# A change to a kernel

A Trainium2 kernel in raw Bass. Each change is traced through the code before it is run; then its result is given, and at the end why.

## The inputs

The reference program's inputs, by name, type and shape:

~~~text
x: float32 [16, 256, 256]
cond_1024: float32 [16, 256]
L0_cond_Wk: float32 [256, 768]
L0_cond_Wr: float32 [256, 768]
L0_ffn_Wg: float32 [8, 256]
L0_ffn_W1: float32 [8, 256, 1024]
L0_ffn_b1: float32 [8, 1024]
L0_ffn_W2: float32 [8, 1024, 256]
L0_ffn_b2: float32 [8, 256]
L1_cond_conv_b: float32 [256]
L1_cond_Wp: float32 [256, 128]
L1_cond_bp: float32 [128]
L1_cond_Ws: float32 [256, 64]
L1_cond_bs: float32 [64]
L1_cond_A_log: float32 [64]
L1_cond_dt_log: float32 [64]
L1_cond_Wo: float32 [64, 256]
L1_cond_bo: float32 [256]
L1_ffn_wqkv: float32 [2, 256, 1536]
L1_ffn_q_scale: float32 [2, 64]
L1_ffn_k_scale: float32 [2, 64]
L1_ffn_wo: float32 [2, 512, 256]
L1_ffn_ln_g: float32 [2, 256]
L1_ffn_ln_b: float32 [2, 256]
L1_ffn_w1: float32 [2, 256, 1364]
L1_ffn_b1: float32 [2, 1364]
L1_ffn_w2: float32 [2, 682, 256]
L1_ffn_b2: float32 [2, 256]
~~~

## The kernel

This version passes the check below. Parts that the changes do not touch are left out, as marked.

~~~python
import numpy as np
import concourse.bass as bass
from concourse import mybir
from concourse.alu_op_type import AluOpType as ALU
from contextlib import ExitStack
ACT = mybir.ActivationFunctionType
# ... lines 7 to 12 stand in the diff
L = 256
D = 256
T = B * L
P = 128
KD = D // P
def gated_recurrence(nc, ctx, mem, A):
    G = 3 * D
    W_SCALE = 256.0
    xt, hst = mem["xt"], mem["hst"]
    sb = lambda n, s, d: ctx.enter_context(nc.sbuf_tensor(n, s, d))
    pb = lambda n, s: ctx.enter_context(nc.psum_tensor(n, s, F32))
    sem = lambda n: ctx.enter_context(nc.semaphore(n))
    wk32 = sb("wk32", [P, KD, G], F32)
    wr32 = sb("wr32", [P, KD, G], F32)
    wk = [sb("wk_hi", [P, KD, G], F16), sb("wk_lo", [P, KD, G], F16)]
    wr = [sb("wr_hi", [P, KD, G], F16), sb("wr_lo", [P, KD, G], F16)]
    xs = [[sb(f"xs_{h}{p}", [P, KD, B], F16) for h in ("hi", "lo")] for p in range(2)]
    x_now = [sb(f"x_now{p}", [P, KD, B], F32) for p in range(2)]
    hh = [[sb(f"h_{h}{p}", [P, KD, B], F16) for h in ("hi", "lo")] for p in range(2)]
# ... lines 32 to 44 left out
    w_scaled, w_hi, w_split = sem("w_scaled"), sem("w_hi"), sem("w_split")
# ... lines 46 to 74 left out
    def _(pool):
        pool.memset(zero[:, :], 0.0).then_inc(zero_ready, 1)
        pool.wait_ge(zero_ready, 1)
        def split_x(i, t_off, first=False):
# ... lines 79 to 86 left out
            nc.gpsimd.tensor_tensor(xs[par][1][:, :, :], x_now[par][:, :, :], xs[par][0][:, :, :],
                                    ALU.subtract).then_inc(x_split, 1)
        def store_h(i, t):
            pool.wait_ge(h_full_ready, U * i + t + 1)
            nc.gpsimd.tensor_copy(hst[:, :, bass.ds(i * (U * B) + t * B, B)], hf[t % 2][:, :, :]).then_inc(h_stored, 1)
# ... lines 92 to 105 left out
    def _(pe):
# ... lines 107 to 128 left out
        pe.wait_ge(w_split, 2)
# ... lines 130 to 152 left out
    def _(dve):
        dve.wait_ge(w_loaded, 32)
        for n, (w, sc) in enumerate([(wr32, 0.25), (wk32, 0.5)]):
            nc.vector.tensor_scalar(w[:, :, 0:2 * D], w[:, :, 0:2 * D], sc * W_SCALE, None, ALU.mult).then_inc(w_scaled, 1)
            nc.vector.tensor_scalar(w[:, :, 2 * D:G], w[:, :, 2 * D:G], 2 * sc * W_SCALE, None, ALU.mult).then_inc(w_scaled, 1)
            dve.wait_ge(w_scaled, 2 * n + 2)
            wp = (wr, wk)[n]
            nc.vector.tensor_copy(wp[0][:, :, :], w[:, :, :]).then_inc(w_hi, 1)
            dve.wait_ge(w_hi, n + 1)
            nc.vector.tensor_tensor(wp[1][:, :, :], w[:, :, :], wp[0][:, :, :], ALU.subtract).then_inc(w_split, 1)
        dve.wait_ge(c_loaded, 16)
        nc.vector.tensor_scalar(cell[:, :, :], cnd[:, :, :], 2.0, None, ALU.mult).then_inc(cell_ready, 1)
# ... lines 165 to 167 left out
        nc.vector.tensor_tensor(hh[1][1][:, :, :], cell[:, :, :], hh[1][0][:, :, :], ALU.subtract).then_inc(h_split, 1)
        def step(i, t):
# ... lines 170 to 172 left out
            nc.vector.scalar_tensor_tensor(fresh[:, :, :], t_fg[:, 0:2, :], 1.0, t_fg[:, 2:4, :],
                                           ALU.subtract, ALU.mult).then_inc(kept, 1)
            dve.wait_ge(kept, t1)
            nc.vector.scalar_tensor_tensor(cell[:, :, :], keep[:, :, :], 0.5, fresh[:, :, :],
                                           ALU.mult, ALU.subtract).then_inc(cell_ready, 1)
            dve.wait_ge(tc_ready, t1)
            nc.vector.scalar_tensor_tensor(hh[par][0][:, :, :], t_o[:, :, :], 1.0, t_c[:, :, :],
                                           ALU.add, ALU.mult).then_inc(h_hi_ready, 1)
            dve.wait_ge(h_stored, t1)
            nc.vector.scalar_tensor_tensor(hf[par][:, :, :], t_o[:, :, :], 1.0, t_c[:, :, :],
                                           ALU.add, ALU.mult).then_inc(h_full_ready, 1)
            dve.wait_ge(h_full_ready, t1)
            nc.vector.tensor_tensor(hh[par][1][:, :, :], hf[par][:, :, :], hh[par][0][:, :, :],
                                    ALU.subtract).then_inc(h_split, 1)
        dve.sem_inc(h_stored, 2)
# ... lines 188 to 190 left out
E = 8
TOP = 2
HID = 1024
KH = HID // P
CAP = int(round(TOP * T * 1.05 / E))
CHUNK = 360
SUB = CHUNK // 3
CPE = -(-CAP // CHUNK)
STRIDE = CPE * CHUNK
NSLOTS = E * STRIDE
NT = T // P
TT = P // B
DROPPED = 4.0 * NSLOTS
def route(nc, ctx, mem, A):
    sb = lambda n, s, d=F32: ctx.enter_context(nc.sbuf_tensor(n, s, d))
    pb = lambda n, s: ctx.enter_context(nc.psum_tensor(n, s, F32))
    sem = lambda n: ctx.enter_context(nc.semaphore(n))
# ... lines 208 to 271 left out
    def _(dve):
# ... lines 273 to 277 left out
        V = nc.vector
# ... lines 279 to 282 left out
        V.tensor_tensor(dl[:, :, :], lg[:, :, :], over(m1[:, :]), ALU.subtract).then_inc(logit_sub, 1)
# ... lines 284 to 286 left out
        then(V.tensor_tensor(g[:, :, :], ex[:, :, :], over(rs[:, :]), ALU.mult))
        cur = g
        for k in range(TOP):
            then(V.tensor_reduce(gk[:, k, :], cur[:, :, :], AX.X, ALU.max))
            then(V.tensor_tensor(eq[:, :, :], cur[:, :, :], over(gk[:, k, :]), ALU.is_equal))
            then(V.scalar_tensor_tensor(cand[:, :, :], eq[:, :, :], -float(E), iota[:, :, :], ALU.mult, ALU.add))
# ... lines 293 to 296 left out
            if k == 0:
                then(V.scalar_tensor_tensor(rest[:, :, :], eq[:, :, :], -2.0, g[:, :, :], ALU.mult, ALU.add))
# ... lines 299 to 304 left out
        then(V.tensor_tensor_scan(flat(scan[:, :, :]), flat(keepcol[:, :, :]), flat(p_same[:, :, :]), 0.0, ALU.mult, ALU.add))
# ... lines 306 to 311 left out
        then(V.tensor_tensor(cv, cv, bv.unsqueeze(2).broadcast_to([P, E * TOP, NT]), ALU.add))
        then(V.tensor_tensor(cv, cv, hv, ALU.mult))
# ... lines 314 to 316 left out
        then(V.tensor_tensor(cw[:, :, :], gk[:, :, :], fits[:, :, :], ALU.mult))
        then(V.tensor_scalar(off[:, :, :], pos[:, :, :], float(CAP - 1), None, ALU.min))
        then(V.scalar_tensor_tensor(sl[:, :, :], idx[:, :, :], float(STRIDE), off[:, :, :], ALU.mult, ALU.add))
        then(V.tensor_scalar(miss[:, :, :], fits[:, :, :], -DROPPED, DROPPED, ALU.mult, ALU.add))
        then(V.tensor_tensor(miss[:, :, :], miss[:, :, :], sl[:, :, :], ALU.add))
        V.tensor_copy(get[:, :, :], sl[:, :, :]).then_inc(put_ready, 1)
        V.tensor_copy(put[:, :, :], miss[:, :, :]).then_inc(put_ready, 1)
    @blk.gpsimd
    def _(pool):
        pool.wait_ge(put_ready, 2)
        pool.wait_ge(rows_ready, NT)
        for n in range(NT):
            for k in range(TOP):
                nc.gpsimd.indirect_dma_start(slots, bass.IndirectOffsetOnAxis(put[:, k, n:n + 1], 0), rows[:, n, :], None,
                                             bounds_check=NSLOTS - 1, oob_is_err=False).then_inc(scattered, 16)
        pool.wait_ge(scattered, 16 * NT * TOP)
def experts(nc, ctx, mem, A):
    sb = lambda n, s, d=F32: ctx.enter_context(nc.sbuf_tensor(n, s, d))
# ... lines 335 to 380 stand in the diff
            pe.wait_ge(r_in[c % 3], 16 * ((CB // 3) * i + c // 3 + 1))
            for s in range(3):
                for k in range(KD):
                    last = nc.tensor.transpose(p_t[:, k, s * SUB:(s + 1) * SUB], rin[c % 3][:, s, k * P:(k + 1) * P], ident[0:SUB, 0:SUB])
# ... lines 385 to 456 stand in the diff
LP = L + PAD
def combine(nc, ctx, mem, A):
    sb = lambda n, s, d=F32: ctx.enter_context(nc.sbuf_tensor(n, s, d))
    sem = lambda n: ctx.enter_context(nc.semaphore(n))
    ident, ydram, x1, get, cw = mem["ident"], mem["ydram"], mem["x1"], mem["get"], mem["cw"]
    NB = 4
    yk = [[sb(f"yk{k}_{q}", [P, D]) for q in range(NB)] for k in range(TOP)]
    xr = [sb(f"xr{q}", [P, D]) for q in range(NB)]
    half = [sb(f"half{q}", [P, D]) for q in range(2)]
    whole = [sb(f"whole{q}", [P, D]) for q in range(2)]
    p_x = [ctx.enter_context(nc.psum_tensor(f"p_x{q}", [P, KD, P], F32)) for q in range(4)]
    gathered = [sem(f"gathered{q}") for q in range(NB)]
    x_rows = [sem(f"x_rows{q}") for q in range(NB)]
# ... lines 470 to 472 left out
    def _(pool):
        for k in range(KD):
            pool.memset(x1[:, k, :, 0:PAD], 0.0).then_inc(padded, 1)
        for n in range(NT):
            if n >= NB:
                pool.wait_ge(whole_ready, n - NB + 1)
            for k in range(TOP):
                nc.gpsimd.indirect_dma_start(yk[k][n % NB][:, :], None, ydram, bass.IndirectOffsetOnAxis(get[:, k, n:n + 1], 0),
# ... lines 481 to 488 left out
    def _(dve):
        for n in range(NT):
# ... lines 491 to 493 left out
            nc.vector.scalar_tensor_tensor(half[n % 2][:, :], yk[0][q][:, :], cw[:, 0, n:n + 1], xr[q][:, :],
                                           ALU.mult, ALU.add).then_inc(half_ready, 1)
# ... lines 496 to 498 left out
            nc.vector.scalar_tensor_tensor(whole[n % 2][:, :], yk[1][q][:, :], cw[:, 1, n:n + 1], half[n % 2][:, :],
                                           ALU.mult, ALU.add).then_inc(whole_ready, 1)
# ... lines 501 to 519 left out
PAIR = 2
# ... lines 521 to 523 left out
def state_scan(nc, ctx, mem, A):
    sb = lambda n, s, d=F32: ctx.enter_context(nc.sbuf_tensor(n, s, d))
    pb = lambda n, s: ctx.enter_context(nc.psum_tensor(n, s, F32))
    sem = lambda n: ctx.enter_context(nc.semaphore(n))
# ... lines 528 to 570 left out
    def _(act):
# ... lines 572 to 576 left out
        act.activation(sp_l[:, :], sp_e[:, :], ACT.Ln, bias=1.0).then_inc(sp_step, 1)
        act.wait_ge(bias_ready, 1)
        def body(i, q):
            n = 2 * i + q
            act.wait_ge(bc_sum, n + 1)
            act.wait_ge(yy_ready, n + 1)
            nc.scalar.activation(zz[q][:, :], p_bc[q][0:NS, :], ACT.Identity, bias=bias[0:NS, :]).then_inc(z_ready, 1)
            nc.scalar.activation(ct[q][:, :], p_bc[q][NS:P, :], ACT.Tanh, bias=bias[NS:P, :]).then_inc(ct_ready, 1)
            act.wait_ge(z_ready, n + 1)
            nc.scalar.activation(az[:, :], zz[q][:, :], ACT.Abs).then_inc(abs_ready, 1)
            act.wait_ge(abs_ready, n + 1)
            nc.scalar.activation(ez[:, :], az[:, :], ACT.Exp, scale=-1.0).then_inc(exp_ready, 1)
            act.wait_ge(exp_ready, n + 1)
            nc.scalar.activation(lz[q][:, :], ez[:, :], ACT.Ln, bias=1.0).then_inc(ln_ready, 1)
            act.wait_ge(u_sum, n + 1)
            nc.scalar.activation(uu[q][:, :], p_u[q][:, :], ACT.Identity, bias=bs[:, :]).then_inc(u_ready, 1)
        def out(i, q):
            n = 2 * i + q
            for m in range(KD):
                act.wait_ge(x2_sum, 2 * n + m + 2)
                nc.scalar.activation(x2[:, m, bass.ds(n * PAIR, PAIR), 1:LX], p_2[m][:, :, :],
                                     ACT.Identity, bias=bo[:, m:m + 1]).then_inc(x2_ready, 1)
# ... lines 599 to 603 left out
    def _(dve):
        V = nc.vector
        dve.wait_ge(loaded, 16 * LOADS)
        for k in range(TAPS):
            V.tensor_scalar(wpk[:, k, :], wp[:, 1, :], cnd[:, 1, k:k + 1], None, ALU.mult).then_inc(setup, 1)
# ... lines 609 to 614 left out
        V.tensor_scalar(prod[:, :], sp_v[:, 0:1], sp_v[:, 1:2], -1.0, ALU.mult, ALU.mult).then_inc(setup, 1)
# ... lines 616 to 618 left out
        V.tensor_scalar(decay[:, :], decay[:, :], prod[:, 0:1], None, ALU.mult).then_inc(setup, 1)
        dve.wait_ge(bias_sum, 1)
        V.tensor_tensor(bias[:, :], p_b[:, :], bp[:, :], ALU.add).then_inc(bias_ready, 1)
        def convolve(i, q):
            n = 2 * i + q
            for k in range(TAPS):
                a = acc[k % 2]
                if k < 2:
                    if k == 0:
                        V.tensor_scalar(a[0][:, :, :], tap(0, i * 2 + q, k), cnd[:, 0, k:k + 1], cb[:, 0:1], ALU.mult, ALU.add).then_inc(part, 1)
                    else:
                        V.tensor_scalar(a[0][:, :, :], tap(0, i * 2 + q, k), cnd[:, 0, k:k + 1], None, ALU.mult).then_inc(part, 1)
                else:
                    dve.wait_ge(part, TAPS * n + k - 1)
                    V.scalar_tensor_tensor(a[(k // 2) % 2][:, :, :], tap(0, i * 2 + q, k), cnd[:, 0, k:k + 1],
                                           a[1 - (k // 2) % 2][:, :, :], ALU.mult, ALU.add).then_inc(part, 1)
# ... lines 635 to 637 left out
        def step(i, q):
# ... lines 639 to 646 left out
            V.scalar_tensor_tensor(d1[:, :], bt[:, :], sp_v[:, 1:2], uu[q][:, :], ALU.mult, ALU.mult).then_inc(d_ready, 1)
# ... lines 648 to 655 left out
            V.tensor_tensor(yy[q][:, :], st[:, :], ct[q][:, :], ALU.mult).then_inc(yy_ready, 1)
        V.sem_inc(yy_ready, 2)
        V.sem_inc(x2_sum, 1)
# ... lines 659 to 669 left out
    def _(pe):
# ... lines 671 to 689 left out
        pe.sem_inc(x2_ready, 1)
# ... lines 691 to 700 left out
DEPTH = 2
HEADS = 8
DH = 64
INNER = HEADS * DH
WIN = 128
HC = INNER // P
FF = int(D * 4 * 2 / 3)
FK = -(-FF // P)
FSZ = [min(P, FF - c * P) for c in range(FK)]
WINS = L // WIN
NQ = PAIR * WINS
UNITS = PAIR * HEADS
# ... lines 713 to 715 left out
def transformer(nc, ctx, mem, A):
    sb = lambda n, s, d=F32: ctx.enter_context(nc.sbuf_tensor(n, s, d))
    sem = lambda n: ctx.enter_context(nc.semaphore(n))
    x2, ident = mem["x2"], mem["ident"]
    wqkv = sb("wqkv", [P, KD, 3 * INNER]); wo = sb("wo_a", [P, HC, D])
    w1 = sb("w1f", [P, KD, 2 * FF]); w2 = sb("w2f", [P, FK, D])
    b1 = sb("b1f", [P, DEPTH, 2 * FK]); b2 = sb("b2f", [P, DEPTH, KD]); lgb = sb("lgb", [P, DEPTH, 2, KD])
# ... lines 723 to 738 left out
    on = sb("on", [P, NQ, INNER]); oT = sb("oT", [P, HC, C2])
# ... lines 740 to 743 left out
    bank = [ctx.enter_context(nc.psum_tensor(f"bank{q}", [P, 512], F32)) for q in range(8)]
    O_BANKS = [[5, 6], [5, 2]]
    DOWN_BANKS = [7, 6]
    cst_in, cst_ready = sem("tr_cst_in"), sem("tr_cst_ready")
    wqkv_in, wo_in, w1_in, w2_in = sem("wqkv_in"), sem("wo_in"), sem("w1_in"), sem("w2_in")
# ... lines 749 to 755 left out
    s_done, sm_ready, probs_ready, pt_done, pt_out, pv_done = (sem(n) for n in ("s_done", "sm_ready", "probs_ready", "pt_done", "pt_out", "pv_done"))
    rinv_ready, on_ready, o_turned, oT_ready, wo_done, xmid_ready = (sem(n) for n in ("rinv_ready", "on_ready", "o_turned", "oT_ready", "wo_done", "xmid_ready"))
    mean_done, xc_ready, sqx_ready, var_done, lnv_ready, rstd_ready, xn_ready = (sem(n) for n in ("mean_done", "xc_ready", "sqx_ready", "var_done", "lnv_ready", "rstd_ready", "xn_ready"))
    g_done, a_done, g_ready, hh_ready, w2_done, x_done = (sem(n) for n in ("g_done", "a_done", "g_ready", "hh_ready", "w2_done", "x_done"))
    def wait(e, s, v):
        if not isinstance(v, int) or v > 0:
            e.wait_ge(s, v)
# ... lines 763 to 765 left out
    heads = lambda a: a.rearrange("p (h d) -> p h d", h=HEADS)
# ... lines 767 to 775 left out
    def _(sp):
# ... lines 777 to 780 left out
        def load_w1(l):
            sp.dma_start(w1[:, :, :], A["L1_ffn_w1"][l].rearrange("(k p) n -> p k n", p=P)).then_inc(w1_in, 16)
        def load_w2(l):
            full = (FK - 1) * P
            sp.dma_start(w2[:, 0:FK - 1, :], A["L1_ffn_w2"][l][0:full].rearrange("(k p) n -> p k n", p=P)).then_inc(w2_in, 16)
            sp.dma_start(w2[0:FF - full, FK - 1, :], A["L1_ffn_w2"][l][full:FF]).then_inc(w2_in, 16)
# ... lines 787 to 799 left out
        sp.wait_ge(a_done, FK * NP_)
        sp.wait_ge(g_done, FK * NP_)
# ... lines 802 to 805 left out
    def _(pool):
        pool.memset(mean_w[:, :], 1.0 / D).then_inc(cst_ready, 1)
        pool.memset(eps[:, :], 1e-5).then_inc(cst_ready, 1)
        def body(n, att, ffn):
            if att is None:
                return
            l, p = att
            wait(pool, qkv_done, 12 * n)
            if l:
                wait(pool, x_done, 2 * (n - NP_ + 1) + 1)
            for k in range(KD):
                last = nc.gpsimd.tensor_copy(hs[:, k, :, :], x2[:, k, bass.ds(p * PAIR, PAIR), :])
            last.then_inc(hs_ready, 1)
            for m in range(2 * NQ):
                pool.wait_ge(rot_ready, 8 * n + m + 1)
                t = qk[m // 2][m % 2]
                nc.gpsimd.tensor_tensor(t[:, :], t[:, :], rs[m % 2][:, :], ALU.add).then_inc(added, 1)
            pool.wait_ge(rn_ready, n + 1)
            for m in range(2 * NQ):
                pool.wait_ge(added, 8 * n + m + 1)
                t = qk[m // 2][m % 2]
                nc.gpsimd.tensor_tensor(heads(t[:, :]), heads(t[:, :]),
                                        rn[:, m // 2, m % 2, :].unsqueeze(2).broadcast_to([P, HEADS, DH]), ALU.mult).then_inc(normed, 1)
        turns(pool, body)
    @blk.tensor
    def _(pe):
        mm, tr = nc.tensor.matmul, nc.tensor.transpose
        def qkv_products(n):
            pe.wait_ge(hs_ready, n + 1)
            for m in range(3 * NQ):
                t, w = divmod(m, 3)
                if m < 5:
                    wait(pe, *[(xmid_ready, 2 * n), (xmid_ready, 2 * n), (on_ready, 4 * n), (xc_ready, 2 * n), (lnv_ready, n)][m])
# ... lines 839 to 849 left out
        def ffn_up(f):
            pe.wait_ge(xn_ready, 2 * f + 2)
            for c in range(FK):
                for half in (1, 0):
                    if half:
                        if c == 0:
                            pe.wait_ge(on_ready, 4 * f + 4)
                        elif c == 1:
                            pe.wait_ge(x_done, 2 * f + 1)
                        else:
                            pe.wait_ge(g_ready, FK * f + c - 1)
                    else:
                        if c == 0:
                            pe.wait_ge(x_done, 2 * f + 1)
                        else:
                            pe.wait_ge(hh_ready, FK * f + c + 1)
# ... lines 866 to 870 left out
        def ffn_down(f, m, c0, c1, attends=True):
            if c0 == 0:
                pe.wait_ge(hh_ready, FK * f + FK + 1)
                if m == 1:
                    pe.wait_ge(on_ready, 4 * f + 4 + 2) if attends else wait(pe, g_ready, FK * f + FK)
            for c in range(c0, c1):
                last = mm(bank[DOWN_BANKS[m]][:, :], w2[0:FSZ[c], c, m * P:(m + 1) * P], hh[0:FSZ[c], c, :], start=(c == 0), stop=(c == FK - 1))
            if c1 == FK:
                last.then_inc(w2_done, 1)
# ... lines 880 to 889 left out
        def scores(n, u):
            s, h = divmod(u, HEADS)
            if u >= 2:
                pe.wait_ge(sm_ready, UNITS * n + u - 1)
            r = slice(DH * (h % 2), DH * (h % 2) + DH)
            q, k = qkT[0][r, h // 2, :], qkT[1][r, h // 2, :]
            b = s * L
            mm(bank[u % 2][:, 0:WIN], q[:, b:b + WIN], k[:, b:b + WIN], start=True, stop=True)
            mm(bank[u % 2][:, WIN:SC], q[:, b + WIN:b + L], k[:, b:b + L], start=True, stop=True).then_inc(s_done, 1)
        def turn_probs(n, u):
            pe.wait_ge(probs_ready, UNITS * n + u + 1)
            if u >= 2:
                pe.wait_ge(pt_out, UNITS * n + u - 1)
            for c in range(3):
                last = tr(bank[3 + u % 2][:, c * P:(c + 1) * P], pr[u % 3][:, c * P:(c + 1) * P], ident[:, :])
            last.then_inc(pt_done, 1)
        def values(n, u):
            s, h = divmod(u, HEADS)
            pe.wait_ge(pt_out, UNITS * n + u + 1)
            if u == 0:
                wait(pe, g_ready, FK * n)
            if u == HEADS:
                pe.wait_ge(on_ready, 4 * n + 1)
            hd = slice(h * DH, (h + 1) * DH)
            t = pT[u % 2]
            mm(bank[O_BANKS[s][0]][:, hd], t[:, 0, :], vv[2 * s][:, hd], start=True, stop=True)
            mm(bank[O_BANKS[s][1]][:, hd], t[:, 1, :], vv[2 * s][:, hd], start=True, stop=False)
            mm(bank[O_BANKS[s][1]][:, hd], t[:, 2, :], vv[2 * s + 1][:, hd], start=False, stop=True).then_inc(pv_done, 1)
        def turn_o(n, q):
            pe.wait_ge(on_ready, 4 * n + q + 1)
            if q < 2:
                pe.wait_ge(pt_out, UNITS * n + UNITS)
            else:
                pe.wait_ge(oT_ready, 4 * n + q - 1)
            for c in range(HC):
                last = tr(bank[3 + q % 2][:, c * P:(c + 1) * P], on[:, q, c * P:(c + 1) * P], ident[:, :])
            last.then_inc(o_turned, 1)
        def project(n):
            pe.wait_ge(oT_ready, 4 * n + 4)
            pe.wait_ge(sm_ready, UNITS * n + UNITS)
            for m in range(KD):
                for c in range(HC):
                    last = mm(bank[m][:, :], wo[:, c, m * P:(m + 1) * P], oT[:, c, :], start=(c == 0), stop=(c == HC - 1))
                last.then_inc(wo_done, 1)
        def mean(n, p):
            pe.wait_ge(xmid_ready, 2 * n + 2)
            for k in range(KD):
                last = mm(pair(bank[3][:, :]), mean_w[:, :], x_mid(k, p, k), start=(k == 0), stop=(k == KD - 1))
            last.then_inc(mean_done, 1)
        def variance(n):
            pe.wait_ge(sqx_ready, n + 1)
# ... lines 941 to 947 stand in the diff
                if isinstance(n, int):
                    pe.wait_ge(wqkv_in, 16 * (att[0] + 1))
                qkv_products(n)
            if ffn is not None:
                ffn_up(f)
            if att is not None:
                turn_qk(n)
                pe.wait_ge(qkT_ready, 8 * n + 8)
# ... lines 956 to 964 stand in the diff
                        values(n, b - 3)
                turn_o(n, 0)
                turn_o(n, 1)
            elif ffn is not None:
                ffn_down(f, 0, 0, FK, False)
            if att is not None:
                turn_o(n, 2)
                turn_o(n, 3)
# ... lines 973 to 984 stand in the diff
                pe.wait_ge(w1_in, 16 * (att[0] + 1))
                pe.wait_ge(w2_in, 32 * (att[0] + 1))
                if n:
                    pe.wait_ge(x_done, 2 * f + 2)
                for j in range(2 * FK):
                    half, c = divmod(j, FK)
                    o = half * FF + c * P
                    for k in range(KD):
                        last = mm(bank[7][0:FSZ[c], j:j + 1], w1[:, k, o:o + FSZ[c]], lgb[:, att[0], 1, k:k + 1], start=(k == 0), stop=(k == KD - 1))
                last.then_inc(b1_sum, 1)
        pe.wait_ge(cst_ready, 2)
        pe.wait_ge(cst_in, 96)
        pe.sem_inc(w2_done, 1)
        turns(pe, body)
    @blk.scalar
    def _(act):
        S = nc.scalar.activation
        def body(n, att, ffn):
            f = n - 1
            if att is not None:
                wait(act, pv_done, UNITS * n)
                for t in range(NQ):
                    for w in range(2):
                        m = 2 * t + w
                        act.wait_ge(qkv_done, 12 * n + 3 * t + w + 1)
                        wait(act, ss_ready, 8 * n + m - 1)
                        S(sq[m % 2][:, :], bank[QB(3 * t + w)][:, :], ACT.Square).then_inc(sq_ready, 1)
                    act.wait_ge(qkv_done, 12 * n + 3 * t + 3)
                    S(vv[t][:, :], bank[QB(3 * t + 2)][:, :], ACT.Copy).then_inc(v_ready, 1)
                act.wait_ge(ss_ready, 8 * n + 8)
                S(nrm[:, :, :, :], ss[:, :, :, :], ACT.Sqrt).then_inc(nrm_ready, 1)
            if ffn is not None:
                act.wait_ge(b1_ready, ffn[0] + 1)
                for c in range(FK):
                    act.wait_ge(g_done, FK * f + c + 1)
                    act.wait_ge(hh_ready, FK * f + max(c - 1, 0) + 1)
                    S(gg[c % 2][0:FSZ[c], :], bank[5 + c % 2][0:FSZ[c], :], ACT.Gelu, bias=b1e[0:FSZ[c], FK + c:FK + c + 1]).then_inc(g_ready, 1)
            if att is None:
                return
            wait(act, s_done, UNITS * n)
            for m in range(2 * NQ):
                act.wait_ge(qk_turned, 8 * n + m + 1)
                S(qkT[m % 2][:, :, (m // 2) * WIN:(m // 2 + 1) * WIN], bank[1 + m % 4][:, :].rearrange("p (c t) -> p c t", c=HC),
                  ACT.Copy).then_inc(qkT_ready, 1)
            wait(act, on_ready, 4 * n)
            for u in range(UNITS):
                act.wait_ge(sm_ready, UNITS * n + u + 1)
                wait(act, pt_done, UNITS * n + u - 2)
                r = u % 3
                S(pr[r][:, 0:WIN], sm[r][:, 0:WIN], ACT.Exp, scale=-1.0, bias=mx[:, r, 0:1], accum_out=rsum[:, 0, u:u + 1])
                S(pr[r][:, WIN:SC], sm[r][:, WIN:SC], ACT.Exp, scale=-1.0, bias=mx[:, r, 1:2], accum_out=rsum[:, 1, u:u + 1]).then_inc(probs_ready, 1)
            wait(act, wo_done, 2 * n)
            for q in range(NQ):
                act.wait_ge(o_turned, 4 * n + q + 1)
                S(oT[:, :, q * WIN:(q + 1) * WIN], bank[3 + q % 2][:, :].rearrange("p (c t) -> p c t", c=HC), ACT.Copy).then_inc(oT_ready, 1)
            act.wait_ge(xc_ready, 2 * n + 2)
            wait(act, var_done, n)
            S(sqx[:, :, :], xc[:, :, :], ACT.Square).then_inc(sqx_ready, 1)
            act.wait_ge(var_done, n + 1)
            S(lnv[:, :], bank[4][:, :], ACT.Ln, bias=eps[:, :]).then_inc(lnv_ready, 1)
            act.wait_ge(lnv_ready, n + 1)
            wait(act, xn_ready, 2 * n)
            S(rstd[:, :], lnv[:, :], ACT.Exp, scale=-0.5).then_inc(rstd_ready, 1)
# ... lines 1048 to 1050 left out
    def _(dve):
        V = nc.vector
        def tables(l):
            H = DH // 2
            for w in range(2):
                ql = lambda a, b: qks[:, l, w, a:b].unsqueeze(1).broadcast_to([P, WINS, b - a])
                V.tensor_tensor(tab[:, w, 0, :, :], tabs[:, w, 0, :, :], ql(0, DH), ALU.mult)
                V.tensor_tensor(tab[:, w, 1, :, 0:H], tabs[:, w, 1, :, 0:H], ql(H, DH), ALU.mult)
                last = V.tensor_tensor(tab[:, w, 1, :, H:DH], tabs[:, w, 1, :, H:DH], ql(0, H), ALU.mult)
            last.then_inc(tab_ready, 1)
            dve.wait_ge(tab_ready, l + 1)
        def rotate(n, m):
            t, w = divmod(m, 2)
            win = t % WINS
            H = DH // 2
            src = heads(bank[QB(3 * t + w)][:, :])
            dve.wait_ge(sq_ready, 8 * n + m + 1)
            c = lambda a, b, i: tab[:, w, i, win, a:b].unsqueeze(1).broadcast_to([P, HEADS, b - a])
            V.tensor_tensor(heads(qk[t][w][:, :]), src, c(0, DH, 0), ALU.mult)
            wait(dve, added, 8 * n + m - 1)
            o = heads(rs[m % 2][:, :])
            V.tensor_tensor(o[:, :, 0:H], src[:, :, H:DH], c(0, H, 1), ALU.mult)
            V.tensor_tensor(o[:, :, H:DH], src[:, :, 0:H], c(H, DH, 1), ALU.mult).then_inc(rot_ready, 1)
            V.tensor_reduce(ss[:, t, w, :], heads(sq[m % 2][:, :]), AX.X, ALU.add).then_inc(ss_ready, 1)
        def norms(n):
# ... lines 1076 to 1079 left out
            wait(dve, normed, 8 * n)
            V.reciprocal(fl(rn[:, :, :, :]), fl(nrm[:, :, :, :])).then_inc(rinvn_ready, 1)
            dve.wait_ge(rinvn_ready, n + 1)
            V.tensor_scalar(rn[:, :, 0, :], rn[:, :, 0, :], QK_SCALE, None, ALU.mult).then_inc(rn_ready, 1)
        def gate(f, c):
            dve.wait_ge(g_ready, FK * f + c + 1)
            dve.wait_ge(a_done, FK * f + c + 1)
            V.scalar_tensor_tensor(hh[0:FSZ[c], c, :], bank[7][0:FSZ[c], :], b1e[0:FSZ[c], c:c + 1], gg[c % 2][0:FSZ[c], :],
                                   ALU.add, ALU.mult).then_inc(hh_ready, 1)
        def mask_scores(n, u):
            dve.wait_ge(s_done, UNITS * n + u + 1)
            wait(dve, probs_ready, UNITS * n + u - 2)
            dve.sem_inc(s_seen, 1)
            r = u % 3
            for w, (a, b) in enumerate(((0, WIN), (WIN, SC))):
                last = V.tensor_tensor_reduce(out=sm[r][:, a:b], in0=bank[u % 2][:, a:b], in1=mask[:, a:b], scale=-1.0, scalar=3e38,
                                              op0=ALU.add, op1=ALU.min, accum_out=mx[:, r, w:w + 1])
            last.then_inc(sm_ready, 1)
        def probs_out(n, u):
# ... lines 1099 to 1114 stand in the diff
                V.tensor_tensor(x_mid(m, p), pair(bank[m][:, :]), x_mid(m, p), ALU.add).then_inc(xmid_ready, 1)
        def centre(n, p):
            dve.wait_ge(mean_done, n + 1)
            dve.wait_ge(xmid_ready, 2 * n + 2)
            for k in range(KD):
                V.tensor_tensor(pair(xc[:, k, :]), x_mid(k, p, k), pair(bank[3][:, :]), ALU.subtract).then_inc(xc_ready, 1)
        def scale(n, l):
            dve.wait_ge(rstd_ready, n + 1)
            wait(dve, a_done, FK * n)
            for k in range(KD):
                V.scalar_tensor_tensor(xn[:, k, :], xc[:, k, :], lgb[:, l, 0, k:k + 1], rstd[:, :], ALU.mult, ALU.mult).then_inc(xn_ready, 1)
        def finish(f, l, p, m):
            dve.wait_ge(w2_done, 2 * f + m + 2)
            V.scalar_tensor_tensor(x_mid(m, p), pair(bank[DOWN_BANKS[m]][:, :]), b2[:, l, m:m + 1], x_mid(m, p), ALU.add, ALU.add).then_inc(x_done, 1)
        def body(n, att, ffn):
            f = n - 1
            if att is not None:
                if isinstance(n, int):
                    tables(att[0])
                wait(dve, qk_turned, 8 * n)
                for m in range(2 * NQ):
                    rotate(n, m)
                norms(n)
            if ffn is not None:
                dve.wait_ge(w2_done, 2 * f + 1)
                for c in range(FK):
# ... lines 1141 to 1153 stand in the diff
                residual(n, att[1])
                centre(n, att[1])
                scale(n, att[0])
            if ffn is not None:
                finish(f, ffn[0], ffn[1], 1)
            if att is not None and isinstance(n, int):
                dve.wait_ge(b1_sum, att[0] + 1)
                V.tensor_tensor(b1e[:, 0:FK - 1], bank[7][:, 0:FK - 1], b1[:, att[0], 0:FK - 1], ALU.add)
                V.tensor_tensor(b1e[:, FK:2 * FK - 1], bank[7][:, FK:2 * FK - 1], b1[:, att[0], FK:2 * FK - 1], ALU.add)
                z = FSZ[-1]
                V.tensor_tensor(b1e[0:z, FK - 1:2 * FK:FK], bank[7][0:z, FK - 1:2 * FK:FK], b1[0:z, att[0], FK - 1:2 * FK:FK],
                                ALU.add).then_inc(b1_ready, 1)
                dve.wait_ge(b1_ready, att[0] + 1)
        dve.wait_ge(cst_in, 96)
        for s in (x_done, hh_ready):
            dve.sem_inc(s, 1)
        turns(dve, body)
def finish_output(nc, ctx, mem, A):
    sem = lambda n: ctx.enter_context(nc.semaphore(n))
# ... lines 1173 to 1236 left out
def shape_constants():
# ... lines 1238 to 1250 left out
    own, before = np.where(j <= i, 0, NEVER), np.where(j >= i, 0, NEVER)
# ... lines 1252 to 1259 left out
    return {
        "rot_tabs": tabs, "mask": mask, "ident": np.eye(P, dtype=f), "route_masks": routes.transpose(1, 0, 2),
        "iota": np.broadcast_to(np.tile(np.arange(E, dtype=f), NT), (P, NT * E)),
        "keepcol": np.broadcast_to(keepcol.ravel(), (P, E * TOP * NT)),
    }
def layouts(x, cond_1024, L0_ffn_Wg, L0_ffn_b1, L1_cond_conv_b, L1_cond_bp, L1_cond_bs, L1_cond_A_log, L1_cond_dt_log, L1_cond_bo,
            L1_ffn_q_scale, L1_ffn_k_scale, L1_ffn_ln_g, L1_ffn_ln_b, L1_ffn_b1, L1_ffn_b2, **whole):
    cols = lambda a: a.reshape(KD, P).T
    b1 = np.zeros((DEPTH, 2, FK * P), np.float32)
# ... lines 1269 to 1284 left out
    arrays, A = {}, {}
    for name, a in given.items():
        arrays[f"in_{name}"] = np.ascontiguousarray(a)
        A[name] = nc.dram_tensor(f"in_{name}", a.shape, mybir.dt.from_np(a.dtype), kind="ExternalInput").ap()
# ... lines 1289 to 1293 left out
~~~

## The check

Each version is built for the chip and then run in the instruction-level simulator with its race detector on. The run must end, and the outputs must be finite and agree with the reference within bounds. A version can fail by a data race, a semaphore race, a deadlock, NaN or inf, wrong values, a read of memory that it has not written, or a refusal by the build. The simulator fills memory that was never written with NaN and refuses most reads of bytes that still belong to an earlier tile. The race detector takes semaphore waits and drains, with what follows from them, as order. Queue order serves between TensorE's matmuls and transposes, except in the row-tile case below; on another engine it does not order a compute instruction's write after an earlier compute instruction's read, whatever the distance. It also counts as data races, when nothing orders them, two engines on one PSUM bank and 32-partition quadrant, reads included; two matmuls from different row tiles of one tiling mode into one bank and quadrant; and two Pool instructions in which different Q7 cores both read or both write the same 16 partitions, the cores being counted from each operand's start partition. A wait on an engine's compute instruction covers its earlier compute instructions. Most reads of SBUF or PSUM bytes last written under another tensor's name are refused, padding included.

## Change 1, to the kernel above

~~~diff
--- before.py
+++ after.py
@@ -7,6 +7,7 @@
 AX = mybir.AxisListType
 F32 = mybir.dt.float32
 F16 = mybir.dt.float16
+F32R = mybir.dt.float32r
 U32 = mybir.dt.uint32
 I32 = mybir.dt.int32
 B = 16
@@ -335,46 +336,54 @@
     pb = lambda n, s: ctx.enter_context(nc.psum_tensor(n, s, F32))
     sem = lambda n: ctx.enter_context(nc.semaphore(n))
     ident, slots, ydram = mem["ident"], mem["slots"], mem["ydram"]
-    w1 = [sb(f"w1_{q}", [P, KD, HID]) for q in range(2)]
-    w2 = [sb(f"w2_{q}", [P, KH, D]) for q in range(2)]
+    w1_raw, w2_raw = sb("w1_raw", [P, KD, HID]), sb("w2_raw", [P, KH, D])
+    w1 = [[sb(f"w1_{h}{q}", [P, KD, HID], F32R) for h in ("hi", "lo")] for q in range(2)]
+    w2 = [[sb(f"w2_{h}{q}", [P, KH, D], F32R) for h in ("hi", "lo")] for q in range(2)]
     b1 = [sb(f"b1_{q}", [P, KH]) for q in range(2)]
     b2 = [sb(f"b2_{q}", [P, D]) for q in range(2)]
     rin = [sb(f"rin{q}", [SUB, 3, D]) for q in range(3)]
-    xin = sb("xin", [P, KD, CHUNK])
-    hid = sb("hid", [P, KH, CHUNK])
+    xin = [[sb(f"xin_{h}{q}", [P, KD, CHUNK], F32R) for h in ("hi", "lo")] for q in range(2)]
+    gelu = [sb(f"gelu{q}", [P, CHUNK]) for q in range(3)]
+    hid = [[sb(f"hid_{h}{q}", [P, KH, CHUNK], F32R) for h in ("hi", "lo")] for q in range(2)]
     yout = [sb(f"yout{q}", [SUB, 3, D]) for q in range(2)]
     p_t = pb("p_t", [P, KD, 512])
     p_h = [pb(f"p_h{q}", [P, CHUNK]) for q in range(3)]
     p_y = [pb(f"p_y{q}", [SUB, D]) for q in range(3)]
-    w_in = [sem(f"w_in{q}") for q in range(2)]
+    w_in, b_in, w_hi, w_split = sem("w_in"), sem("b_in"), sem("w_hi"), sem("w_split")
     r_in = [sem(f"r_in{q}") for q in range(3)]
-    turned, xin_ready, h_sum, h_ready, y_sum, y_ready = (sem(n) for n in ("turned", "xin_ready", "h_sum", "h_ready", "y_sum", "y_ready"))
+    turned, xin_hi, xin_ready, h_sum, gelu_ready, h_hi, h_ready, y_sum, y_ready = (
+        sem(n) for n in ("turned", "xin_hi", "xin_ready", "h_sum", "gelu_ready", "hid_hi", "h_ready", "y_sum", "y_ready"))
     y_stored = [sem(f"y_stored{q}") for q in range(2)]
     CB = 2 * CPE
     NI = E // 2
     blk = ctx.enter_context(nc.Block())
     sv = slots.rearrange("(a s p) d -> a p s d", p=SUB, s=3)
     yv = ydram.rearrange("(a s p) d -> a p s d", p=SUB, s=3)
+    HALVES = ((0, 0), (0, 1), (1, 0))
     @blk.sync
     def _(sp):
         sp.sem_inc(turned, CB)
+        sp.sem_inc(w_split, 2)
         def weights(i, q):
+            e = i * 2 + q
+            sp.wait_ge(w_split, 2 * e + 2)
+            sp.dma_start(w1_raw[:, :, :], A["L0_ffn_W1"].rearrange("e (k p) n -> e p k n", p=P)[bass.ds(e, 1)].rearrange("o p k n -> (o p) k n")).then_inc(w_in, 16)
+            sp.dma_start(w2_raw[:, :, :], A["L0_ffn_W2"].rearrange("e (k p) n -> e p k n", p=P)[bass.ds(e, 1)].rearrange("o p k n -> (o p) k n")).then_inc(w_in, 16)
+        def biases(i, q):
+            e = i * 2 + q
             sp.wait_ge(y_ready, 3 * CB * i + 3 * CPE * (q + 1))
-            e = i * 2 + q
-            sp.dma_start(w1[q][:, :, :], A["L0_ffn_W1"].rearrange("e (k p) n -> e p k n", p=P)[bass.ds(e, 1)].rearrange("o p k n -> (o p) k n")).then_inc(w_in[q], 16)
-            sp.dma_start(w2[q][:, :, :], A["L0_ffn_W2"].rearrange("e (k p) n -> e p k n", p=P)[bass.ds(e, 1)].rearrange("o p k n -> (o p) k n")).then_inc(w_in[q], 16)
-            sp.dma_start(b1[q][:, :], A["b1T"][:, bass.ds(e * KH, KH)]).then_inc(w_in[q], 16)
-            sp.dma_start(b2[q][:, :], A["L0_ffn_b2"][bass.ds(e, 1), :].broadcast_to([P, D])).then_inc(w_in[q], 16)
+            sp.dma_start(b1[q][:, :], A["b1T"][:, bass.ds(e * KH, KH)]).then_inc(b_in, 16)
+            sp.dma_start(b2[q][:, :], A["L0_ffn_b2"][bass.ds(e, 1), :].broadcast_to([P, D])).then_inc(b_in, 16)
         def slot_rows(i, c):
             sp.wait_ge(turned, CB + CB * i + c - 2)
             sp.dma_start(rin[c % 3][:, :, :], sv[bass.ds(i * CB + c, 1)].rearrange("o p s d -> (o p) s d")).then_inc(r_in[c % 3], 16)
-        def body(i):
+        with sp.Fori(0, NI) as i:
             for q in range(2):
                 weights(i, q)
                 for c in range(CPE):
                     slot_rows(i, q * CPE + c)
-        with sp.Fori(0, NI) as i:
-            body(i)
+                    if c == 0:
+                        biases(i, q)
     @blk.tensor
     def _(pe):
         def turn(i, c):
@@ -385,72 +394,126 @@
             last.then_inc(turned, 1)
         def up(i, c):
             q = c // CPE
-            pe.wait_ge(w_in[q], 64 * i + 64)
+            if c % CPE == 0:
+                pe.wait_ge(w_split, 2 * (2 * i + q) + 3)
             pe.wait_ge(xin_ready, CB * i + c + 1)
             for j in range(KH):
-                pe.wait_ge(h_ready, KH * (CB * i + c) + j + 1)
+                pe.wait_ge(gelu_ready, KH * (CB * i + c) + j + 1)
+                out = p_h[(c * KH + j) % 3][:, :]
                 for k in range(KD):
-                    last = nc.tensor.matmul(p_h[(c * KH + j) % 3][:, :], w1[q][:, k, j * P:(j + 1) * P], xin[:, k, :],
-                                            start=(k == 0), stop=(k == KD - 1))
+                    for a, b in HALVES:
+                        last = nc.tensor.matmul(out, w1[q][a][:, k, j * P:(j + 1) * P], xin[c % 2][b][:, k, :],
+                                                start=(k == 0 and a + b == 0), stop=(k == KD - 1 and a == 1))
                 last.then_inc(h_sum, 1)
         def down(i, c):
             q = c // CPE
+            if c % CPE == 0:
+                pe.wait_ge(w_split, 2 * (2 * i + q) + 4)
             pe.wait_ge(h_ready, KH * (CB * i + c + 1) + 3)
             for s in range(3):
                 pe.wait_ge(y_ready, 3 * (CB * i + c) + s + 3 * CB - 2)
                 for j in range(KH):
-                    last = nc.tensor.matmul(p_y[s][:, :], hid[:, j, s * SUB:(s + 1) * SUB], w2[q][:, j, :],
-                                            start=(j == 0), stop=(j == KH - 1))
+                    for a, b in HALVES:
+                        last = nc.tensor.matmul(p_y[s][:, :], hid[c % 2][a][:, j, s * SUB:(s + 1) * SUB], w2[q][b][:, j, :],
+                                                start=(j == 0 and a + b == 0), stop=(j == KH - 1 and a == 1))
                 last.then_inc(y_sum, 1)
-        def body(i, tail=False):
+        def body(i, first=False, tail=False):
             for c in range(CB):
                 up(i, c)
                 if not (tail and c == CB - 1):
                     turn(i, c + 1)
-                down(i, c)
+                if c:
+                    down(i, c - 1)
+                elif not first:
+                    down(i - 1, CB - 1)
         turn(0, 0)
-        with pe.Fori(0, NI - 1) as i:
+        body(0, first=True)
+        with pe.Fori(1, NI - 1) as i:
             body(i)
-        body(NI - 1, True)
+        body(NI - 1, tail=True)
+        down(NI - 1, CB - 1)
     @blk.scalar
     def _(act):
+        act.sem_inc(gelu_ready, 3)
         act.sem_inc(h_ready, 3)
         with act.Fori(0, NI) as i:
             for c in range(CB):
+                if c % CPE == 0:
+                    act.wait_ge(b_in, 32 * (2 * i + c // CPE) + 32)
                 for j in range(KH):
-                    act.wait_ge(h_sum, KH * (CB * i + c) + j + 1)
-                    nc.scalar.activation(hid[:, j, :], p_h[(c * KH + j) % 3][:, :], ACT.Gelu,
-                                         bias=b1[c // CPE][:, j:j + 1]).then_inc(h_ready, 1)
+                    u = c * KH + j
+                    act.wait_ge(h_sum, KH * CB * i + u + 1)
+                    act.wait_ge(h_ready, KH * CB * i + u + 1)
+                    nc.scalar.activation(gelu[u % 3][:, :], p_h[u % 3][:, :], ACT.Gelu,
+                                         bias=b1[c // CPE][:, j:j + 1]).then_inc(gelu_ready, 1)
     @blk.vector
     def _(dve):
         dve.sem_inc(y_ready, 3 * CB)
         def take(i, c):
+            hi, lo = xin[c % 2]
             dve.wait_ge(turned, CB * i + CB + c + 1)
-            for k in range(KD):
-                last = nc.vector.tensor_copy(xin[:, k, :], p_t[:, k, 0:CHUNK])
-            last.then_inc(xin_ready, 1)
+            nc.vector.tensor_copy(hi[:, :, :], p_t[:, :, 0:CHUNK]).then_inc(xin_hi, 1)
+            dve.wait_ge(xin_hi, CB * i + c + 1)
+            nc.vector.tensor_tensor(lo[:, :, :], p_t[:, :, 0:CHUNK], hi[:, :, :].bitcast(F32), ALU.subtract).then_inc(xin_ready, 1)
+        def weights_hi(i, q):
+            e = i * 2 + q
+            for n, (raw, (hi, lo)) in enumerate(((w1_raw, w1[q]), (w2_raw, w2[q]))):
+                dve.wait_ge(w_in, 32 * e + 16 * n + 16)
+                nc.vector.tensor_copy(hi[:, :, :], raw[:, :, :]).then_inc(w_hi, 1)
+        def split_hidden(i, c):
+            hi, lo = hid[c % 2]
+            for j in range(KH):
+                u = c * KH + j
+                dve.wait_ge(gelu_ready, KH * CB * i + u + 4)
+                nc.vector.tensor_copy(hi[:, j, :], gelu[u % 3][:, :]).then_inc(h_hi, 1)
+                dve.wait_ge(h_hi, KH * CB * i + u + 1)
+                nc.vector.tensor_tensor(lo[:, j, :], gelu[u % 3][:, :], hi[:, j, :].bitcast(F32), ALU.subtract).then_inc(h_ready, 1)
         def bias(i, c):
             if not (isinstance(i, int) and i == 0 and c < 2):
                 dve.wait_ge(y_stored[c % 2], 16 * (CB // 2 * i + c // 2))
             for s in range(3):
                 dve.wait_ge(y_sum, 3 * (CB * i + c) + s + 1)
                 nc.vector.tensor_tensor(yout[c % 2][:, s, :], p_y[s][:, :], b2[c // CPE][0:SUB, :], ALU.add).then_inc(y_ready, 1)
-        def body(i, tail=False):
+        def body(i, first=False, tail=False):
             for c in range(CB):
+                split_hidden(i, c)
                 if not (tail and c == CB - 1):
                     take(i, c + 1)
-                bias(i, c)
+                if c:
+                    bias(i, c - 1)
+                elif not first:
+                    bias(i - 1, CB - 1)
+                if c == 0:
+                    weights_hi(i, 1)
+                elif c == CPE and not tail:
+                    weights_hi(i + 1, 0)
         take(0, 0)
-        body(0)
+        weights_hi(0, 0)
+        body(0, first=True)
         with dve.Fori(1, NI - 1) as i:
             body(i)
-        body(NI - 1, True)
+        body(NI - 1, tail=True)
+        bias(NI - 1, CB - 1)
     @blk.gpsimd
     def _(pool):
-        with pool.Fori(0, NI) as i:
-            for c in range(CB):
+        def weights_lo(i, q):
+            e = i * 2 + q
+            for n, (raw, (hi, lo)) in enumerate(((w1_raw, w1[q]), (w2_raw, w2[q]))):
+                pool.wait_ge(w_hi, 2 * e + n + 1)
+                pool.tensor_tensor(lo[:, :, :], raw[:, :, :], hi[:, :, :].bitcast(F32), ALU.subtract).then_inc(w_split, 1)
+        def store(i, q):
+            for c in range(q * CPE, (q + 1) * CPE):
                 pool.wait_ge(y_ready, 3 * (CB * i + c + 1) + 3 * CB)
                 pool.dma_start(yv[bass.ds(i * CB + c, 1)].rearrange("o p s d -> (o p) s d"), yout[c % 2][:, :, :]).then_inc(y_stored[c % 2], 16)
+        weights_lo(0, 0)
+        with pool.Fori(0, NI - 1) as i:
+            weights_lo(i, 1)
+            store(i, 0)
+            weights_lo(i + 1, 0)
+            store(i, 1)
+        weights_lo(NI - 1, 1)
+        store(NI - 1, 0)
+        store(NI - 1, 1)
         for q in range(2):
             pool.wait_ge(y_stored[q], 16 * (CB // 2) * NI)
 PAD = 15
@@ -941,7 +1004,7 @@
             for k in range(KD):
                 last = mm(bank[4][:, :], mean_w[:, :], sqx[:, k, :], start=(k == 0), stop=(k == KD - 1))
             last.then_inc(var_done, 1)
-        FILL = [0, 1, 2, 3, 7, 11]
+        FILL = [[0, 2, 4, 6, 8, 11], [13, 16, 18]]
         def body(n, att, ffn):
             f = n - 1
             if att is not None:
@@ -956,9 +1019,11 @@
                 for b in range(UNITS + 3):
                     if b < UNITS:
                         scores(n, b)
-                    if ffn is not None and b in FILL:
-                        c = FILL.index(b)
-                        ffn_down(f, 0, c, c + 1)
+                    if ffn is not None:
+                        for m in range(KD):
+                            if b in FILL[m]:
+                                c = FILL[m].index(b)
+                                ffn_down(f, m, c, c + 1)
                     if 2 <= b < UNITS + 2:
                         turn_probs(n, b - 2)
                     if b >= 3:
@@ -973,12 +1038,10 @@
                 if isinstance(n, int):
                     pe.wait_ge(wo_in, 16 * (att[0] + 1))
                 project(n)
-            if ffn is not None:
-                ffn_down(f, 1, 0, FK // 2, att is not None)
             if att is not None:
                 mean(n, att[1])
             if ffn is not None:
-                ffn_down(f, 1, FK // 2, FK, att is not None)
+                ffn_down(f, 1, len(FILL[1]) if att is not None else 0, FK, att is not None)
             if att is not None:
                 variance(n)
             if att is not None and isinstance(n, int):
@@ -1099,16 +1162,16 @@
             dve.wait_ge(pt_done, UNITS * n + u + 1)
             wait(dve, pv_done, UNITS * n + u - 1)
             V.tensor_copy(pT[u % 2][:, :, :], bank[3 + u % 2][:, 0:SC].rearrange("p (c t) -> p c t", c=3)).then_inc(pt_out, 1)
-        def normalise(n, s):
+        def normalise(n, s, w):
             us = slice(s * HEADS, (s + 1) * HEADS)
-            dve.wait_ge(pv_done, UNITS * n + (s + 1) * HEADS)
-            if s == 0:
-                wait(dve, o_turned, 4 * n)
-            V.reciprocal(rinv[:, :, us], rsum[:, :, us]).then_inc(rinv_ready, 1)
-            dve.wait_ge(rinv_ready, 2 * n + s + 1)
-            for w in range(WINS):
-                V.tensor_tensor(heads(on[:, 2 * s + w, :]), heads(bank[O_BANKS[s][w]][:, :]),
-                                rinv[:, w, us].unsqueeze(2).broadcast_to([P, HEADS, DH]), ALU.mult).then_inc(on_ready, 1)
+            if w == 0:
+                dve.wait_ge(pv_done, UNITS * n + (s + 1) * HEADS)
+                if s == 0:
+                    wait(dve, o_turned, 4 * n)
+                V.reciprocal(rinv[:, :, us], rsum[:, :, us]).then_inc(rinv_ready, 1)
+                dve.wait_ge(rinv_ready, 2 * n + s + 1)
+            V.tensor_tensor(heads(on[:, 2 * s + w, :]), heads(bank[O_BANKS[s][w]][:, :]),
+                            rinv[:, w, us].unsqueeze(2).broadcast_to([P, HEADS, DH]), ALU.mult).then_inc(on_ready, 1)
         def residual(n, p):
             for m in range(KD):
                 dve.wait_ge(wo_done, 2 * n + m + 1)
@@ -1141,13 +1204,16 @@
                     gate(f, c)
             if att is not None:
                 for b in range(UNITS + 2):
+                    if b == HEADS + 3:
+                        normalise(n, 0, 0)
                     if b < UNITS:
                         mask_scores(n, b)
                     if b >= 2:
                         probs_out(n, b - 2)
                     if b == HEADS + 3:
-                        normalise(n, 0)
-                normalise(n, 1)
+                        normalise(n, 0, 1)
+                for w in range(WINS):
+                    normalise(n, 1, w)
             if ffn is not None:
                 finish(f, ffn[0], ffn[1], 0)
             if att is not None:
~~~

### Trace

1. The diff in order.
- `F32R` is added.
- Experts' buffers: `w1_raw`, `w2_raw`; hi/lo F32R pairs of `w1`, `w2`, `xin`, `hid`; three `gelu`.
- Semaphores: `w_in` becomes one semaphore; `b_in`, `w_hi`, `w_split`, `xin_hi`, `gelu_ready`, `h_hi` are new.
- SP: weights load into the raw buffers; biases load after the first slot row.
- PE: three products per k; `down` lags one chunk.
- ACT writes `gelu`; DVE splits `xin`, `hid` and writes weights hi; Pool writes weights lo and stores.
- Transformer: `FILL` per m, second down product from b=13, `normalise` split by window.

2. Constants. T = 4096, CAP = round(2*4096*1.05/8) = 1075, CPE = 3, CB = 6, NI = 4, KH = 8, FF = 682, FK = 6.

3. Space. The experts' own buffers: raw 16384, `w1`+`w2` 65536, biases 2112, `rin` 9216, `xin` 11520, `gelu` 4320, `hid` 46080, `yout` 6144, together 161312 bytes. Other live tensors (`mem`) are allocated in lines left out, so the total cannot be formed. PSUM: `p_t` 2 banks, `p_h` 3, `p_y` 3, that is 8.

4. Does `w_raw` get overwritten early? SP does `sp.sem_inc(w_split, 2)`, then `sp.wait_ge(w_split, 2 * e + 2)`. For e=0 it is 2, met at once; for e=1 it is 4, so both Pool subtractions of expert 0 are done, and they follow `w_hi`. The reuse is ordered. Could Pool's increments race SP's initial 2? Pool needs `w_hi`, which needs `w_in`, which needs DMAs issued after that increment. Ordered.

5. Does DVE read raw weights only after they land? SP issues two DMAs back to back, `w1_raw[...]` and `w2_raw[...]`, both `.then_inc(w_in, 16)`. DVE runs `dve.wait_ge(w_in, 32 * e + 16 * n + 16)`. For e=0, n=0 the wait is 16; for n=1 it is 32. For e=7 they are 240 and 256.
At value 16 both DMAs may be in flight. The Trainium skill's DMA page says that a DMA's 16 counts come from up to 16 SDMA engines that finish independently, and that with two DMAs in flight on one semaphore a wait for the first's total can pass on the second's increments. The same page says completion is not FIFO per issuing engine. So 10 increments from `w1_raw` and 6 from `w2_raw` meet 16, and `nc.vector.tensor_copy(hi[:, :, :], raw[:, :, :])` reads part of `w1_raw` that has not landed.
Does anything separate the two DMAs? Between them on SP there is no wait. The n=1 wait at 32 is a full total and is sound; the n=0 wait is not. The old code waited `64 * i + 64`, the full total of four loads, on a semaphore per q.

6. `b_in`: act waits `32 * (2 * i + c // CPE) + 32`, the total of an expert's two loads. Can expert 1's loads be in flight with expert 0's? `biases(0, 1)` waits `y_ready >= 18`, and DVE gives 18 at the start. Before it SP waits `w_split >= 4` and `turned >= 7` (turn 0). None needs `b_in`. So the value 32 for expert 0 can also be filled partly by expert 1's bias loads. A second instance of the same kind, later in time.

7. `p_h` and `gelu` rotation. PE waits `gelu_ready >= u + 1` with 3 given at the start, so unit u-3 has left `p_h[u % 3]`. ACT waits `h_ready >= u + 1`, so the split of u-3 is done. DVE waits `gelu_ready >= u + 4`: unit u written. Closed. Before the first `down`, `h_ready >= 8 * (c + 1) + 3` covers all splits of the chunk.

8. `hid[c % 2]`: split of c+2 follows `up(c+2)`, which PE issues after `down(c)`; the gelu wait carries that through `h_sum`, and a wait on an engine's compute instruction covers its earlier compute instructions. `xin[c % 2]`: `take(c+2)` waits for turn c+2, issued after `up(c+1)`. `p_t`: turn c+1 follows `up(c)`, which waits `xin_ready >= c + 1`. These hold on every trip.

9. Weights reuse. `weights_hi(i + 1, 0)` runs at c=3 after `bias(i, 2)`, which waits `y_sum` of chunk 2, hence the last `down` with q=0. `weights_hi(i, 1)` at c=0 follows `bias(i - 1, 5)`. Pool's lo writes follow `w_hi`. Is there a cycle? Pool does `weights_lo(i, 1)`, `store(i, 0)`, `weights_lo(i+1, 0)`, `store(i, 1)`; the store of chunk 2 needs `bias(i, 2)` at c=3, and `up(i, 3)` needs only the first. The store of chunk 5 needs the next body's c=0, whose weights are already split. No cycle.

10. Operands. The products read F32R tensors under names that DVE and Pool write; `bitcast(F32)` views keep the tensor. Pool's operands are all SBUF and span 128 partitions alike.

11. Transformer. `ffn_down(f, 1, ...)` at b=13 writes bank 6 after `on_ready >= 4f + 6` = 4n+2, so `normalise(n, 0, 1)` has read bank 6. DVE reaches that in its b=11 turn, needing `values(7)` (PE b=10), scores 11 and `turn_probs(9)` (PE b=11), all issued before. `values(8)` at b=11 waits `on_ready >= 4n + 1`, given by `normalise(n, 0, 0)`, now ahead of `mask_scores(11)`. Bank 7 for m=0 ends at b=11, before `finish(..., 0)`. With att None, c runs from 0 to FK. No fault appears.

12. Weighing. Step 5 holds on the first expert, on every run: the two loads always share `w_in` without a wait between, and the wait at 16 can be met by either's increments. Step 6 repeats it on `b_in`. The stale reads that could follow are a consequence of that wait. The forecast is a semaphore race at `w_in`.

Verdict before the run: it fails with a semaphore race (chance of passing: 4 in 100).

### Result

The version failed with a semaphore race.

~~~text
SemaphoreRace: DVE (I-5441) waits for semaphore $139 w_in >= 16, which can be met by SP (I-2316) (incremented it to 16) and also by SP (I-2317) (incremented it to 32): on hardware the wait may pass after either.
~~~

## Trying a fix

Step 5 found it: SP's I-2316 and I-2317, the `w1_raw` and `w2_raw` loads, can each meet DVE's `w_in >= 16`. Each load needs its own semaphore, which keeps the staged waits. Step 6's twin on `b_in` needs one per `q`, since expert 1's biases may overlap expert 0's.

~~~diff
--- before.py
+++ after.py
@@ -350,5 +350,6 @@
     p_h = [pb(f"p_h{q}", [P, CHUNK]) for q in range(3)]
     p_y = [pb(f"p_y{q}", [SUB, D]) for q in range(3)]
-    w_in, b_in, w_hi, w_split = sem("w_in"), sem("b_in"), sem("w_hi"), sem("w_split")
+    w_in, b_in = [sem(f"w_in{n}") for n in range(2)], [sem(f"b_in{q}") for q in range(2)]
+    w_hi, w_split = sem("w_hi"), sem("w_split")
     r_in = [sem(f"r_in{q}") for q in range(3)]
     turned, xin_hi, xin_ready, h_sum, gelu_ready, h_hi, h_ready, y_sum, y_ready = (
@@ -368,11 +369,11 @@
             e = i * 2 + q
             sp.wait_ge(w_split, 2 * e + 2)
-            sp.dma_start(w1_raw[:, :, :], A["L0_ffn_W1"].rearrange("e (k p) n -> e p k n", p=P)[bass.ds(e, 1)].rearrange("o p k n -> (o p) k n")).then_inc(w_in, 16)
-            sp.dma_start(w2_raw[:, :, :], A["L0_ffn_W2"].rearrange("e (k p) n -> e p k n", p=P)[bass.ds(e, 1)].rearrange("o p k n -> (o p) k n")).then_inc(w_in, 16)
+            sp.dma_start(w1_raw[:, :, :], A["L0_ffn_W1"].rearrange("e (k p) n -> e p k n", p=P)[bass.ds(e, 1)].rearrange("o p k n -> (o p) k n")).then_inc(w_in[0], 16)
+            sp.dma_start(w2_raw[:, :, :], A["L0_ffn_W2"].rearrange("e (k p) n -> e p k n", p=P)[bass.ds(e, 1)].rearrange("o p k n -> (o p) k n")).then_inc(w_in[1], 16)
         def biases(i, q):
             e = i * 2 + q
             sp.wait_ge(y_ready, 3 * CB * i + 3 * CPE * (q + 1))
-            sp.dma_start(b1[q][:, :], A["b1T"][:, bass.ds(e * KH, KH)]).then_inc(b_in, 16)
-            sp.dma_start(b2[q][:, :], A["L0_ffn_b2"][bass.ds(e, 1), :].broadcast_to([P, D])).then_inc(b_in, 16)
+            sp.dma_start(b1[q][:, :], A["b1T"][:, bass.ds(e * KH, KH)]).then_inc(b_in[q], 16)
+            sp.dma_start(b2[q][:, :], A["L0_ffn_b2"][bass.ds(e, 1), :].broadcast_to([P, D])).then_inc(b_in[q], 16)
         def slot_rows(i, c):
             sp.wait_ge(turned, CB + CB * i + c - 2)
@@ -440,5 +441,5 @@
             for c in range(CB):
                 if c % CPE == 0:
-                    act.wait_ge(b_in, 32 * (2 * i + c // CPE) + 32)
+                    act.wait_ge(b_in[c // CPE], 32 * i + 32)
                 for j in range(KH):
                     u = c * KH + j
@@ -459,5 +460,5 @@
             e = i * 2 + q
             for n, (raw, (hi, lo)) in enumerate(((w1_raw, w1[q]), (w2_raw, w2[q]))):
-                dve.wait_ge(w_in, 32 * e + 16 * n + 16)
+                dve.wait_ge(w_in[n], 16 * e + 16)
                 nc.vector.tensor_copy(hi[:, :, :], raw[:, :, :]).then_inc(w_hi, 1)
         def split_hidden(i, c):
~~~

The next load on `w_in[n]` follows `w_split >= 2 * e + 2`, hence Pool's subtractions, `w_hi` and the DVE wait. The next pair on `b_in[q]` follows the `y_ready` wait, which follows the ACT wait that counted both earlier loads. Two more semaphores are taken and no memory. The main risk is a fault that the early stop hid, such as the float32r products missing the bounds; the remaining waits recount cleanly. Chance of passing: 80 in 100.

The patched version passed the check.

The run confirms that the patched version passes the whole check in the simulator; it was not run on a chip. The patch cures the fault: each load of `w_in` is now counted alone, and no wait is added. Nothing of the change is given up, since the `w1` copy still need not wait for `w2_raw`. The `b_in` hunk was not tested alone, so its need rests on step 6.

## Why change 1 failed

A wait below the full total of the DMAs in flight together on a semaphore does not show that a particular one of them has landed; the Trainium skill's DMA page gives the ground, that the counts come from engines which finish independently. Before the change `64 * i + 64` was that total for a `w_in[q]`, and the `y_ready` wait held back the next loads on it.

A chip could be harmed: the same page reports stale reads on trn2 from two in-flight DMAs sharing a semaphore. Here `tensor_copy` could read an unlanded part of `w1_raw` (not run).

The trace in hindsight. Step 5 decided it, and its account of the missing wait between the two loads holds. Step 6 named a second instance on `b_in`, which the message does not reach; its counts stand, as `biases(0, 1)` waits for 18 and DVE gives 3 * CB = 18 at the start. The patched version removes both.

Step 3 could not form a total of the space, because the lines that allocate `mem` are left out. The patched version keeps the same buffers and passes, so the build accepts the space. Its pass also bears out the forecast's statement that the remaining waits recount cleanly.

To carry over. When a change merges loads onto one semaphore, check each wait that counts fewer increments than the semaphore can receive: it is sound only where every increment that it does not count is ordered after the wait, or after the increments that it counts.
